# A change to a kernel

A Trainium2 kernel in raw Bass. Each change is traced through the code before it is run; then its result is given, and at the end why.

## The kernel

This version passes the check below. Parts that the changes do not touch are left out, as marked.

~~~python
import concourse.bass as bass
from concourse import mybir
from contextlib import ExitStack
def flamingo_layer_kernel(
    nc: bass.Bass,
    x_rows: bass.AP,
    ctx_cols: bass.AP,
    skip: bass.AP,
    g_xattn: bass.AP,
    g_ffn: bass.AP,
    k: bass.AP,
    router_w: bass.AP,
    gate_w: bass.AP,
    up_w: bass.AP,
    down_w: bass.AP,
    out: bass.AP,
):
    f32 = mybir.dt.float32
    f32r = mybir.dt.float32r
    i32 = mybir.dt.int32
    ALU = mybir.AluOpType
    ACT = mybir.ActivationFunctionType
    AX = mybir.AxisListType.X
    P = 128
    G, _, L = x_rows.shape
    H = k.shape[0]
    J = 8
    NB = P // (2 * J)
    LB = L // P
    COL = NB * J * J
    E, _, I = gate_w.shape
    IB = I // P
    TILES = G + E - 1
    EPS = 1e-5
    NOBODY = 2 * G * P
    KPAD = P + L
    CH = 4
    CW = LB * I // CH
    MW = CH * CW
    kpad = nc.dram_tensor("kpad", [H, KPAD], f32)
    strips = nc.dram_tensor("strips", [H, P, L], f32)
    x2_dram = nc.dram_tensor("x2_dram", [G, P, L], f32)
    xn2_dram = nc.dram_tensor("xn2_dram", [G, P, L], f32)
    sorted_x = nc.dram_tensor("sorted_x", [TILES * P, L + 1], f32)
    base = (nc.sbuf_base + 31) // 32 * 32
    place = [base]
    def put(name, shape, dt=f32, at=None):
        size = 4
        for n in shape[1:]:
            size *= n
        size = (size + 31) // 32 * 32
        if at is None:
            at = place
        t = nc.alloc_sbuf_tensor_at(name, shape, dt, offset=at[0])
        at[0] += size
        return t
    ident = put("ident", [P, P])
    ones = put("ones", [P, P])
# ... lines 59 to 61 left out
    bounds = put("bounds", [P, G])
    iota_t = put("iota_t", [P, TILES])
    tanh_x = put("tanh_x", [P, 1])
    tanh_f = put("tanh_f", [P, 1])
    logits = put("logits", [P, G, E])
    pos = put("pos", [P, G], i32)
    tile_q = put("tile_q", [1, TILES], i32)
    load_e = put("load_e", [1, E], i32)
    end_q = put("end_q", [1, E], i32)
    mark_pool = put("mark_pool", [P, 3])
    mark_dve = put("mark_dve", [P, 1])
    stats = put("stats", [P, 6])
    mv1 = put("mv1", [P, 2])
    ve1 = put("ve1", [P, 1])
    sd1 = put("sd1", [P, 1])
    rs1 = put("rs1", [P, 1])
    mv2 = put("mv2", [P, 2])
    ve2 = put("ve2", [P, 1])
    sd2 = put("sd2", [P, 1])
    rs2 = put("rs2", [P, 1])
    raw = put("raw", [P, CH, CW])
# ... lines 83 to 136 left out
    ends = [put(f"ends{n}", [P, E], f32, rt) for n in range(4)]
# ... lines 138 to 144 left out
    sel_end = put("sel_end", [P, E], f32, rt)
    last_q = put("last_q", [P, E], f32, rt)
    past = put("past", [P, TILES, E], f32, rt)
    tq_f = put("tq_f", [P, TILES], f32, rt)
    ctx = ExitStack()
    with ctx:
        def sem(name):
            return ctx.enter_context(nc.semaphore(name))
        psum = [ctx.enter_context(nc.psum_tensor(f"bank{n}", [P, 512], f32)) for n in range(4)]
        pairs = [ctx.enter_context(nc.psum_tensor(f"pair{n}", [P, 1024], f32)) for n in range(2)]
        y_bank = psum
        v_bank = pairs[0][:, 0:512]
        att_bank = pairs[0][:, 512:1024]
        x2T_bank = pairs[1][:, 0:512]
        log_bank = pairs[1][:, 512:512 + E]
        s_const = sem("s_const")
        s_kzero = sem("s_kzero")
        s_kcopy = sem("s_kcopy")
        s_strip = [sem(f"s_strip{n}") for n in range(3)]
        s_zfill = sem("s_zfill")
        s_small = sem("s_small")
        s_tanh = sem("s_tanh")
        s_x = [sem(f"s_x{n}") for n in range(2)]
        s_c = [sem(f"s_c{n}") for n in range(2)]
        s_cK = [sem(f"s_cK{n}") for n in range(2)]
        s_r = [sem(f"s_r{n}") for n in range(2)]
        s_t = sem("s_t")
        s_x2st = [sem(f"s_x2st{n}") for n in range(2)]
# ... lines 173 to 203 left out
        def wait(eng, s, value):
            if isinstance(value, int) and value <= 0:
                return
            eng.wait_ge(s, value)
        def stages(eng, body):
            body(0, 0, 0)
            body(1, 1, 0)
            with eng.Fori(1, G // 2 - 1) as pair:
                body(2 * pair, 0, pair)
                body(2 * pair + 1, 1, pair)
            body(G - 2, 0, G // 2 - 1)
            body(G - 1, 1, G // 2 - 1)
        def blk(g, size=1):
            if isinstance(g, int):
                return slice(g * size, (g + 1) * size)
            return bass.ds(g * size, size)
        def known(g, test):
            return test(g) if isinstance(g, int) else True
        s_ready = [sem(f"s_ready_{n}") for n in ("gate", "up", "down")]
# ... lines 223 to 228 left out
        def raw_chunk(kind, c):
            return raw[:, c, :] if kind < 2 else raw[:, c, :].rearrange("p (k n) -> p k n", k=2)
        GATE, UP, DOWN = range(3)
        def load_matrix(eng, kind, e, before=None, q_before=0):
            for c in range(CH):
                if before is not None:
                    eng.wait_ge(s_ready[before], q_before * CH + (c + 1))
                eng.dma_start(raw_chunk(kind, c), weight_chunk(kind, e, c)).then_inc(s_wraw[c], 16)
        def slot_parts(kind, slot, c):
            if kind == 2:
                return down_hi[:, c * CW:(c + 1) * CW], down_lo[:, c * CW:(c + 1) * CW]
            w = gate if kind == 0 else up
            o = slot * 2 * MW + c * CW
            return w[:, o:o + CW], w[:, o + MW:o + MW + CW]
        with nc.Block() as block:
            @block.sync
            def _(eng):
                def rows(dram, g):
                    return dram[blk(g), :, :].rearrange("o p n -> (o p) n")
                def load_x(g, u, n):
                    wait(eng, s_xn, g - 1)
                    eng.dma_start(x_in[:, u, :], rows(x_rows, g)).then_inc(s_x[u], 16)
                def load_cK(g, u):
                    wait(eng, s_kv, 2 * (g - 1))
                    wait(eng, s_skip, g - 1)
                    eng.dma_start(cK[:, u, :], rows(ctx_cols, g)).then_inc(s_cK[u], 16)
                def load_cT(g, u):
                    wait(eng, s_p, (g - 1) * 2 * LB)
                    wait(eng, s_skp, g - 1)
                    eng.dma_start(cT[:, u, :], rows(ctx_cols, g)).then_inc(s_c[u], 16)
                def strip_of(g):
                    return bass.AP(kpad, 2 * g * KPAD + P, [[KPAD, 2], [-1, P], [1, L]])
                STRIP_PARTS = [range(1), range(1, G // 2), range(G // 2, G)]
                def make_strips(part):
                    for a in STRIP_PARTS[part]:
                        eng.dma_start(strips[2 * a:2 * a + 2, :, :], strip_of(a)).then_inc(s_strip[part], 16)
                def load_t(g):
                    wait(eng, s_thi, g)
                    wait(eng, s_tlo, g)
                    part = 2 if not isinstance(g, int) or g >= G // 2 else min(g, 1)
                    eng.wait_ge(s_strip[part], 16 * len(STRIP_PARTS[part]))
                    eng.dma_start(t_raw[:, :, :], strips[blk(g, 2), :, :].rearrange("h p n -> p h n"))\
                       .then_inc(s_t, 16)
                def store_x2(g, u):
                    eng.wait_ge(s_x2, g + 1)
                    eng.dma_start(rows(x2_dram, g), x_res[:, u, :]).then_inc(s_x2st[u], 16)
                def store_xn2(g):
                    eng.wait_ge(s_xn2, g + 1)
                    eng.dma_start(rows(xn2_dram, g), xn2[:, :]).then_inc(s_xnst, 16)
                def stage(g, u, n):
                    if known(g, lambda g: g < G - 2):
                        load_x(g + 2, u, n)
                    if known(g, lambda g: g < G - 1):
                        load_cK(g + 1, 1 - u)
                    load_cT(g, u)
                    if known(g, lambda g: g < G - 1):
                        load_t(g + 1)
                    if known(g, lambda g: g >= 2):
                        store_x2(g - 2, u)
                        store_xn2(g - 2)
                        eng.wait_ge(s_x2st[u], 16 * n)
                    eng.dma_start(x_res[:, u, :], rows(x_rows, g)).then_inc(s_r[u], 16)
                    if isinstance(g, int) and g == 0:
                        make_strips(2)
                    if isinstance(g, int) and g == G - 2:
                        eng.wait_ge(s_const, 2)
                        load_matrix(eng, GATE, 0)
                        for t in range(TILES):
                            eng.dma_start(sorted_x[t * P:(t + 1) * P, :], fill[:, :]).then_inc(s_zfill, 16)
                eng.dma_start(kpad[:, P:KPAD], k).then_inc(s_kcopy, 16)
                load_x(0, 0, 0)
                eng.wait_ge(s_const, 1)
                eng.dma_start(kpad[:, 0:P], fill[0:H, 0:P]).then_inc(s_kzero, 16)
                load_x(1, 1, 0)
                load_cK(0, 0)
                eng.wait_ge(s_kcopy, 16)
                eng.wait_ge(s_kzero, 16)
                make_strips(0)
                load_t(0)
                make_strips(1)
                eng.dma_start(tanh_x[:, :], bass.AP(g_xattn.tensor, 0, [[0, P], [1, 1]])).then_inc(s_small, 16)
                eng.dma_start(tanh_f[:, :], bass.AP(g_ffn.tensor, 0, [[0, P], [1, 1]])).then_inc(s_small, 16)
                eng.dma_start(skip_b[:, :], bass.AP(skip.tensor, 0, [[0, P], [1, G * 2 * J]])).then_inc(s_small, 16)
                eng.dma_start(router[:, :, :], router_w.rearrange("(b p) e -> p b e", p=P)).then_inc(s_small, 16)
                stages(eng, stage)
                for g in (G - 2, G - 1):
                    store_x2(g, g % 2)
                    store_xn2(g)
                for u in range(2):
                    eng.wait_ge(s_x2st[u], 16 * (G // 2))
                eng.wait_ge(s_xnst, 16 * G)
                eng.wait_ge(s_zfill, 16 * TILES)
            @block.gpsimd
            def _(eng):
                nc.gpsimd.memset(fill[:, 0:L], 0.0).then_inc(s_const, 1)
                nc.gpsimd.memset(fill[:, L:L + 1], float(NOBODY)).then_inc(s_const, 1)
                nc.gpsimd.memset(ident[:, :], 0.0).then_inc(s_const, 1)
                nc.gpsimd.memset(ones[:, :], 1.0).then_inc(s_const, 1)
                eng.wait_ge(s_const, 4)
                nc.gpsimd.affine_select(out=ident[:, :], in_=ident[:, :], compare_op=ALU.not_equal, fill=1.0,
                                        base=0, pattern=[[-1, P]], channel_multiplier=1).then_inc(s_const, 1)
# ... lines 330 to 334 left out
                def outer(g, u, n, hh):
                    h = 2 * g + hh
                    if hh == 0:
                        eng.wait_ge(s_vT, g + 1)
                        eng.wait_ge(s_cK[u], 16 * (n + 1))
                    wait(eng, s_khi, h - 1)
                    wait(eng, s_klo, h - 1)
                    v = vT[:, u, :].rearrange("p (a r) -> p a r", r=2 * J)[:, :, hh * J:(hh + 1) * J]
                    c = cK[:, u, :].rearrange("p (a r) -> p a r", r=2 * J)[:, :, hh * J:(hh + 1) * J]
                    nc.gpsimd.tensor_tensor(
                        kv[:, hh, :].rearrange("p (a i j) -> p a i j", i=J, j=J),
                        v.unsqueeze(3).broadcast_to([P, LB * NB, J, J]),
                        c.unsqueeze(2).broadcast_to([P, LB * NB, J, J]), ALU.mult).then_inc(s_kv, 1)
                def skip_first(g, u):
                    a = LB * NB
                    wait(eng, s_skw, g)
                    wait(eng, s_skip, g)
                    s_g = skip_b[:, blk(g, 2 * J)]
                    nc.gpsimd.tensor_tensor(
                        vc[:, :].rearrange("p (a r) -> p a r", r=2 * J),
                        vT[:, u, :].rearrange("p (a r) -> p a r", r=2 * J),
                        s_g.unsqueeze(1).broadcast_to([P, a, 2 * J]), ALU.mult).then_inc(s_skv, 1)
                    eng.wait_ge(s_skv, g + 1)
                    nc.gpsimd.tensor_tensor(vc[:, :], vc[:, :], cK[:, u, :], ALU.mult).then_inc(s_skip, 1)
                def skip_last(g, u, n):
                    eng.wait_ge(s_skw, g + 1)
                    eng.wait_ge(s_c[u], 16 * (n + 1))
                    wait(eng, s_att, g - 1)
                    nc.gpsimd.tensor_tensor(
                        prod[:, u, J, :].rearrange("p (a h j) -> p a h j", h=2, j=J),
                        cT[:, u, :].rearrange("p (a h j) -> p a h j", h=2, j=J),
                        skip_w[:, :, :].unsqueeze(3).broadcast_to([P, LB * NB, 2, J]), ALU.mult)\
                        .then_inc(s_skp, 1)
                def add_pairs(g, u, hh):
                    eng.wait_ge(s_p, (2 * g + hh + 1) * LB)
                    terms = prod[:, u, 0:J, :].rearrange("p i (a r) -> p i a r", r=2 * J)[:, :, :, hh * J:(hh + 1) * J]
                    nc.gpsimd.tensor_tensor(terms[:, 0:J // 2], terms[:, 0:J // 2], terms[:, J // 2:J], ALU.add)\
                        .then_inc(s_add, 1)
                def before_conv(g, u, n):
                    outer(g, u, n, 0)
                    skip_first(g, u)
                    outer(g, u, n, 1)
                def stage(g, u, n):
                    if known(g, lambda g: g >= 1):
                        add_pairs(g - 1, 1 - u, 1)
                    skip_last(g, u, n)
                    if known(g, lambda g: g < G - 1):
                        before_conv(g + 1, 1 - u, n + u)
                    add_pairs(g, u, 0)
                eng.wait_ge(s_small, 64)
                before_conv(0, 0, 0)
                stages(eng, stage)
                add_pairs(G - 1, 1, 1)
            @block.scalar
            def _(act):
                def root1(g):
                    act.wait_ge(s_var1, g + 1)
                    nc.scalar.activation(sd1[:, :], ve1[:, :], ACT.Sqrt).then_inc(s_sd1, 1)
                def strip_hi(g, u):
                    act.wait_ge(s_t, 16 * (g + 1))
                    wait(act, s_y, (g - 1) * 2 * LB)
                    nc.scalar.activation(t_hi[:, u, :, :], t_raw[:, :, :], ACT.Copy).then_inc(s_thi, 1)
                def v_out(g, u):
                    act.wait_ge(s_vtr, g + 1)
                    wait(act, s_kv, 2 * (g - 1))
                    wait(act, s_skip, g - 1)
                    nc.scalar.activation(vT[:, u, :], v_bank, ACT.Copy).then_inc(s_vT, 1)
                def kv_high(g, u, hh):
                    h = 2 * g + hh
                    act.wait_ge(s_kv, h + 1)
                    wait(act, s_y, (h - 3) * LB)
                    nc.scalar.activation(kv_hi[:, u, hh, :], kv[:, hh, :], ACT.Copy).then_inc(s_khi, 1)
                def logits_out(g):
                    act.wait_ge(s_log, g + 1)
                    nc.scalar.activation(logits[:, blk(g), :].rearrange("p o e -> p (o e)"), log_bank, ACT.Copy)\
                        .then_inc(s_logc, 1)
                def root2(g):
                    act.wait_ge(s_var2, g + 1)
                    nc.scalar.activation(sd2[:, :], ve2[:, :], ACT.Sqrt).then_inc(s_sd2, 1)
# ... lines 414 to 418 left out
                def stage(g, u, n):
                    more = known(g, lambda g: g < G - 1)
                    before = known(g, lambda g: g >= 1)
                    if known(g, lambda g: g < G - 2):
                        root1(g + 2)
                    if more:
                        kv_high(g + 1, 1 - u, 0)
                    if known(g, lambda g: g >= 2):
                        logits_out(g - 2)
                    if before:
                        root2(g - 1)
                    if more:
                        strip_hi(g + 1, 1 - u)
                        kv_high(g + 1, 1 - u, 1)
                    if known(g, lambda g: g < G - 2):
                        v_out(g + 2, u)
                    if before:
                        xn2T_out(g - 1)
# ... lines 437 to 441 left out
                kv_high(0, 0, 0)
                act.wait_ge(s_small, 64)
                nc.scalar.activation(tanh_x[:, :], tanh_x[:, :], ACT.Tanh).then_inc(s_tanh, 1)
                nc.scalar.activation(tanh_f[:, :], tanh_f[:, :], ACT.Tanh).then_inc(s_tanh, 1)
# ... lines 446 to 452 left out
            def _(dve):
                def norm_first(src, mv, ve, done, steps, g):
# ... lines 455 to 458 left out
                    dve.wait_ge(steps, 3 * g + 2)
                    nc.vector.tensor_scalar(ve[:, :], mv[:, 1:2], EPS, None, ALU.add).then_inc(done, 1)
                def norm_last(dst, src, mv, sd, rs, s_sd, done, steps, g):
                    dve.wait_ge(s_sd, g + 1)
# ... lines 463 to 466 left out
                def ln1(g, u, n):
                    dve.wait_ge(s_x[u], 16 * (n + 1))
                    norm_first(x_in[:, u, :], mv1, ve1, s_var1, s_ln1, g)
                    wait(dve, s_vtr, g)
                    norm_last(xn[:, :], x_in[:, u, :], mv1, sd1, rs1, s_sd1, s_xn, s_ln1, g)
                def strip_lo(g, u):
                    dve.wait_ge(s_thi, g + 1)
                    wait(dve, s_y, (g - 1) * 2 * LB)
                    nc.vector.tensor_tensor(t_lo[:, u, :, :], t_raw[:, :, :], t_hi[:, u, :, :].bitcast(f32),
                                            ALU.subtract).then_inc(s_tlo, 1)
                def kv_low(g, u, hh):
                    h = 2 * g + hh
                    dve.wait_ge(s_khi, h + 1)
                    wait(dve, s_y, (h - 3) * LB)
                    nc.vector.tensor_tensor(kv_lo[:, u, hh, :], kv[:, hh, :], kv_hi[:, u, hh, :].bitcast(f32),
                                            ALU.subtract).then_inc(s_klo, 1)
                def product(g, u, n, hh, lb):
                    h = 2 * g + hh
                    if hh == 0 and lb == 0:
                        dve.wait_ge(s_c[u], 16 * (n + 1))
                        wait(dve, s_att, g - 1)
                    dve.wait_ge(s_y, h * LB + lb + 1)
                    c = cT[:, u, lb * P:(lb + 1) * P].rearrange("p (b r) -> p b r", r=2 * J)
                    c = c[:, :, hh * J:(hh + 1) * J].unsqueeze(3).broadcast_to([P, NB, J, J])
                    dst = prod[:, u, 0:J, lb * P:(lb + 1) * P].rearrange("p i (b r) -> p b i r", r=2 * J)
                    nc.vector.tensor_tensor(dst[:, :, :, hh * J:(hh + 1) * J],
                                            y_bank[lb][:, :].rearrange("p (b i j) -> p b i j", i=J, j=J),
                                            c, ALU.mult).then_inc(s_p, 1)
                def residual(g, u, n):
                    dve.wait_ge(s_att, g + 1)
# ... lines 497 to 500 left out
                def ln2_first(g, u):
                    dve.wait_ge(s_x2, g + 1)
                    norm_first(x_res[:, u, :], mv2, ve2, s_var2, s_ln2, g)
                def ln2_last(g, u):
                    wait(dve, s_x2tr, g)
                    wait(dve, s_xnst, 16 * g)
                    norm_last(xn2[:, :], x_res[:, u, :], mv2, sd2, rs2, s_sd2, s_xn2, s_ln2, g)
                def skip_sum(g):
                    dve.wait_ge(s_skip, g + 1)
                    wait(dve, s_skp, g)
                    nc.vector.tensor_reduce(skip_w[:, :, :],
                                            vc[:, :].rearrange("p (a h i) -> p a h i", h=2, i=J), AX, ALU.add)\
                        .then_inc(s_skw, 1)
                def stage(g, u, n):
                    more = known(g, lambda g: g < G - 1)
                    before = known(g, lambda g: g >= 1)
                    product(g, u, n, 0, 0)
                    product(g, u, n, 0, 1)
                    if known(g, lambda g: g < G - 2):
                        ln1(g + 2, u, n + 1)
                    product(g, u, n, 0, 2)
                    if before:
                        residual(g - 1, 1 - u, n - 1 + u)
                        ln2_first(g - 1, 1 - u)
                    product(g, u, n, 0, 3)
                    if before:
                        ln2_last(g - 1, 1 - u)
                    if more:
                        kv_low(g + 1, 1 - u, 0)
                        strip_lo(g + 1, 1 - u)
                    product(g, u, n, 1, 0)
                    product(g, u, n, 1, 1)
                    if more:
                        skip_sum(g + 1)
                    product(g, u, n, 1, 2)
                    if more:
                        kv_low(g + 1, 1 - u, 1)
                    product(g, u, n, 1, 3)
                ln1(0, 0, 0)
                ln1(1, 1, 0)
                strip_lo(0, 0)
                kv_low(0, 0, 0)
                skip_sum(0)
                kv_low(0, 0, 1)
                dve.wait_ge(s_tanh, 2)
                stages(dve, stage)
                residual(G - 1, 1, G // 2 - 1)
# ... lines 548 to 550 left out
            def _(pe):
                def transposes(bank, src, done):
                    for b in range(LB):
                        last = nc.tensor.transpose(bank[:, b * P:(b + 1) * P], src[:, b * P:(b + 1) * P],
                                                   ident[:, :])
                    last.then_inc(done, 1)
                def v_in(g):
                    pe.wait_ge(s_xn, g + 1)
                    wait(pe, s_vT, g)
                    transposes(v_bank, xn, s_vtr)
                def conv(g, u, hh, blocks):
                    h = 2 * g + hh
                    for lb in blocks:
# ... lines 564 to 568 left out
                        for mb in range(lb + 1):
                            d = lb - mb
                            for n, (t, v) in enumerate(((t_hi, kv_hi), (t_hi, kv_lo), (t_lo, kv_hi))):
                                last = nc.tensor.matmul(
                                    y_bank[lb][:, :], t[:, u, hh, d * P:(d + 1) * P],
                                    v[:, u, hh, mb * COL:(mb + 1) * COL],
                                    start=(mb == 0 and n == 0), stop=(mb == lb and n == 2))
                        last.then_inc(s_y, 1)
                def logits_of(g):
                    pe.wait_ge(s_xn2T, g + 1)
                    wait(pe, s_logc, g)
                    for b in range(LB):
                        last = nc.tensor.matmul(log_bank, xn2T[:, b, :], router[:, b, :],
                                                start=(b == 0), stop=(b == LB - 1))
                    last.then_inc(s_log, 1)
                def sum_heads(g, u):
                    pe.wait_ge(s_add, 2 * (g + 1))
# ... lines 586 to 588 left out
                    for lb in range(LB):
                        for i in terms:
                            last = nc.tensor.matmul(att_bank[:, lb * P:(lb + 1) * P],
                                                    prod[:, u, i, lb * P:(lb + 1) * P], ident[:, :],
                                                    start=(i == 0), stop=(i == J), is_transpose=True)
                    last.then_inc(s_att, 1)
                def x2_in(g):
                    pe.wait_ge(s_xn2, g + 1)
                    wait(pe, s_xn2T, g)
                    transposes(x2T_bank, xn2, s_x2tr)
                def stage(g, u, n):
                    before = known(g, lambda g: g >= 1)
                    conv(g, u, 0, (0, 1, 2))
                    if known(g, lambda g: g >= 2):
                        logits_of(g - 2)
                    if before:
                        sum_heads(g - 1, 1 - u)
                    conv(g, u, 0, (3,))
                    conv(g, u, 1, (0, 1, 2))
                    if known(g, lambda g: g < G - 2):
                        v_in(g + 2)
                    if before:
                        x2_in(g - 1)
                    conv(g, u, 1, (3,))
# ... lines 613 to 628 left out
        with nc.Block() as block:
            @block.sync
            def _(eng):
                for n in range(4):
                    q = G // 4
                    eng.dma_start(xn_all[:, n * q:(n + 1) * q, 0:L],
                                  xn2_dram[n * q:(n + 1) * q, :, :].rearrange("g p n -> p g n")).then_inc(s_xall[n], 16)
                load_matrix(eng, UP, 0, GATE, 0)
                load_matrix(eng, DOWN, 0, UP, 0)
            @block.scalar
            def _(act):
                for kind in (GATE, UP):
                    for c in range(CH):
                        act.wait_ge(s_wraw[c], 16 * (kind + 1))
                        nc.scalar.activation(slot_parts(kind, 0, c)[0], raw[:, c, :], ACT.Copy).then_inc(s_whi, 1)
            @block.tensor
            def _(pe):
                pe.wait_ge(s_hot, 1)
                flat = hot[:, :, :].rearrange("p g e -> p (g e)")
                nc.tensor.matmul(psum[0][:, 0:G * E], upper[:, :], flat, start=True, stop=True)
                nc.tensor.matmul(psum[1][:, 0:G * E], ones[:, :], flat, start=True, stop=True).then_inc(s_cnt, 1)
            @block.vector
            def _(dve):
                done = [0]
                def step(instruction):
                    done[0] += 1
                    instruction.then_inc(s_rt, 1)
                    dve.wait_ge(s_rt, done[0])
                V = nc.vector
# ... lines 658 to 678 left out
                step(V.tensor_reduce(n_tiles[:, :], over[:, :, :], AX, ALU.add))
                step(V.tensor_scalar(n_tiles[:, 0:1], n_tiles[:, 0:1], 1.0, None, ALU.max))
                step(V.tensor_scalar(used[:, :], n_tiles[:, :], 0.0, None, ALU.is_gt))
                step(V.tensor_copy(ends[0][:, :], n_tiles[:, :]))
                step(V.tensor_copy(ranks[0][:, :], used[:, :]))
                for n, shift in enumerate((1, 2, 4)):
                    for s in (ends, ranks):
                        V.tensor_copy(s[n + 1][:, 0:shift], s[n][:, 0:shift])
                        step(V.tensor_tensor(s[n + 1][:, shift:E], s[n][:, shift:E], s[n][:, 0:E - shift], ALU.add))
                end_e, rank_e = ends[3], ranks[3]
                step(V.tensor_tensor(base_e[:, :], end_e[:, :], n_tiles[:, :], ALU.subtract))
                step(V.tensor_scalar(base_e[:, :], base_e[:, :], float(P), None, ALU.mult))
                step(V.tensor_tensor(dst[:, :, :], src[:, :, :], total[:, :, :], ALU.subtract))
                step(V.tensor_tensor(dst[:, :, :], psum[0][:, 0:G * E].rearrange("p (g e) -> p g e", e=E),
                                     dst[:, :, :], ALU.add))
                step(V.tensor_tensor(dst[:, :, :], dst[:, :, :], base_e[:, :].unsqueeze(1).broadcast_to(ge), ALU.add))
                step(V.tensor_tensor(dst[:, :, :], dst[:, :, :], hot[:, :, :], ALU.mult))
                step(V.tensor_reduce(pos_f[:, :], dst[:, :, :], AX, ALU.add))
                V.tensor_copy(pos[:, :], pos_f[:, :]).then_inc(s_pos, 1)
                ee = [P, E, E]
                step(V.tensor_scalar(last_q[:, :], iota_e[:, :], rank_e[:, E - 1:E], -1.0, ALU.subtract, ALU.is_ge))
                step(V.tensor_scalar(last_q[:, :], last_q[:, :], float(TILES), None, ALU.mult))
                step(V.tensor_scalar(rank_e[:, :], rank_e[:, :], -1.0, None, ALU.add))
                step(V.tensor_tensor(match[:, :, :], rank_e[:, :].unsqueeze(1).broadcast_to(ee),
                                     iota_e[:, :].unsqueeze(2).broadcast_to(ee), ALU.is_equal))
                step(V.tensor_tensor(match[:, :, :], match[:, :, :], used[:, :].unsqueeze(1).broadcast_to(ee),
                                     ALU.mult))
                step(V.tensor_tensor(match2[:, :, :], match[:, :, :], iota_e[:, :].unsqueeze(1).broadcast_to(ee),
                                     ALU.mult))
                step(V.tensor_reduce(sel_e[:, :], match2[:, :, :], AX, ALU.add))
                step(V.tensor_tensor(match2[:, :, :], match[:, :, :], end_e[:, :].unsqueeze(1).broadcast_to(ee),
                                     ALU.mult))
                step(V.tensor_reduce(sel_end[:, :], match2[:, :, :], AX, ALU.add))
                step(V.tensor_tensor(sel_end[:, :], sel_end[:, :], last_q[:, :], ALU.max))
                te = [P, TILES, E]
                step(V.tensor_tensor(past[:, :, :], iota_t[:, :].unsqueeze(2).broadcast_to(te),
                                     sel_end[:, :].unsqueeze(1).broadcast_to(te), ALU.is_ge))
                step(V.tensor_reduce(tq_f[:, :], past[:, :, :], AX, ALU.add))
                V.tensor_copy(load_e[:, :], sel_e[0:1, :])
                V.tensor_copy(end_q[:, :], sel_end[0:1, :])
                V.tensor_copy(tile_q[:, :], tq_f[0:1, :]).then_inc(s_tab, 1)
                for kind in (GATE, UP):
                    for c in range(CH):
                        hi, lo = slot_parts(kind, 0, c)
                        dve.wait_ge(s_whi, kind * CH + c + 1)
                        V.tensor_tensor(lo, raw[:, c, :], hi.bitcast(f32), ALU.subtract).then_inc(s_ready[kind], 1)
            @block.gpsimd
            def _(eng):
                nc.gpsimd.iota(xn_all[:, :, L:L + 1], pattern=[[P, G]], base=0, channel_multiplier=1,
                               allow_small_or_imprecise_dtypes=True).then_inc(s_num, 1)
                eng.wait_ge(s_num, 1)
                eng.wait_ge(s_pos, 1)
                for g in range(G):
                    if g % (G // 4) == 0:
                        eng.wait_ge(s_xall[g // (G // 4)], 16)
                    nc.gpsimd.indirect_dma_start(
                        out=sorted_x[:, :], out_offset=bass.IndirectOffsetOnAxis(ap=pos[:, g:g + 1], axis=0),
                        in_=xn_all[:, g, :], in_offset=None).then_inc(s_scat[g], 16)
                for g in range(G):
                    eng.wait_ge(s_scat[g], 16)
# ... lines 739 to 742 left out
        s_xs = sem("s_xs")
# ... lines 744 to 755 left out
        s_ys = sem("s_ys")
        s_next = sem("s_next")
        s_held = sem("s_held")
        s_ids = sem("s_ids")
        s_clean = sem("s_clean")
        s_x2s = sem("s_x2s")
        s_add = sem("s_add_y")
        s_out = sem("s_out")
        FIRST = 5
        def tiles(eng, body):
            body(0)
            with eng.Fori(1, TILES - 2) as t:
                body(t)
            body(TILES - 2)
            body(TILES - 1)
        def flat(t):
            return t[:, :, :].rearrange("p b t -> p (b t)")
        with nc.Block() as block:
            @block.sync
            def _(eng):
                def expert(q):
                    return eng.value_load(load_e[0:1, blk(q)], min_val=0, max_val=E - 1)
                second_e = expert(1)
                load_matrix(eng, GATE, second_e, DOWN, 0)
                load_matrix(eng, UP, second_e, GATE, 1)
                def load_three(q, before, q_before):
                    ahead = expert(q + 2)
                    load_matrix(eng, GATE, ahead, before, q_before)
                    load_matrix(eng, UP, ahead, GATE, q + 2)
                    load_matrix(eng, DOWN, expert(q + 1), UP, q + 2)
                load_three(0, UP, 1)
                with eng.Fori(1, E - 2) as q:
                    load_three(q, DOWN, q)
                load_matrix(eng, DOWN, expert(E - 1), DOWN, E - 2)
            @block.vector
            def _(dve):
                def split_matrix(kind, slot, count):
                    for c in range(CH):
                        hi, lo = slot_parts(kind, slot, c)
                        dve.wait_ge(s_wraw[c], (count + 1) * 16)
                        nc.vector.tensor_copy(hi, raw[:, c, :]).then_inc(s_whi, 1)
                        dve.wait_ge(s_whi, count * CH + (c + 1))
                        nc.vector.tensor_tensor(lo, raw[:, c, :], hi.bitcast(f32), ALU.subtract)\
                            .then_inc(s_ready[kind], 1)
                split_matrix(DOWN, 0, 2)
                split_matrix(GATE, 1, 3)
                split_matrix(UP, 1, 4)
                with dve.Fori(0, E // 2 - 1) as pair:
                    for u in range(2):
                        q = 2 * pair + u
                        end = dve.value_load(end_q[0:1, blk(q)], min_val=1, max_val=TILES)
                        dve.wait_ge(s_gate, end)
                        split_matrix(GATE, u, 3 * q + FIRST)
                        dve.wait_ge(s_up, end)
                        split_matrix(UP, u, 3 * q + (FIRST + 1))
                        dve.wait_ge(s_down, end)
                        split_matrix(DOWN, 0, 3 * q + (FIRST + 2))
                end = dve.value_load(end_q[0:1, E - 2:E - 1], min_val=1, max_val=TILES)
                dve.wait_ge(s_down, end)
                split_matrix(DOWN, 0, 3 * E - 1)
            @block.scalar
            def _(act):
                def load(t):
                    act.dma_start(xs[:, :], sorted_x[blk(t, P), :]).then_inc(s_xs, 16)
                def x_parts(t):
                    act.wait_ge(s_xtr, t + 1)
                    nc.scalar.activation(flat(xT_hi), x_bank[:, :], ACT.Copy)
                    wait(act, s_xlo, t)
                    nc.scalar.activation(xT_raw[:, :], x_bank[:, :], ACT.Copy).then_inc(s_xT, 1)
                def out_tile(t):
                    act.wait_ge(s_down, t + 1)
                    wait(act, s_out, 16 * t)
                    nc.scalar.activation(ys[:, :], out_bank[:, :], ACT.Copy, scale=tanh_f[:, 0:1]).then_inc(s_ys, 1)
                def tile(t):
                    act.wait_ge(s_gate, t + 1)
                    nc.scalar.activation(hid[:, :], gate_bank[:, :], ACT.Silu).then_inc(s_silu, 1)
                    act.wait_ge(s_up, t + 1)
                    wait(act, s_hlo, t)
                    nc.scalar.activation(mid[:, :], up_bank[:, :], ACT.Copy).then_inc(s_upc, 1)
                    if known(t, lambda t: t < TILES - 1):
                        x_parts(t + 1)
                    if known(t, lambda t: t > 0):
                        out_tile(t - 1)
                    if known(t, lambda t: t < TILES - 2):
                        act.wait_ge(s_next, t + 2)
                        load(t + 2)
                    act.wait_ge(s_htr, t + 1)
                    act.wait_ge(s_hid, t + 1)
                    for n in range(2):
                        nc.scalar.activation(hT_hi[:, n * LB:(n + 1) * LB, :].rearrange("p b t -> p (b t)"),
                                             h_bank[n][:, :], ACT.Copy)
                    for n in range(2):
                        last = nc.scalar.activation(mid[:, n * 512:(n + 1) * 512], h_bank[n][:, :], ACT.Copy)
                    last.then_inc(s_hT, 1)
                load(0)
                x_parts(0)
                act.wait_ge(s_next, 1)
                load(1)
                tiles(act, tile)
                out_tile(TILES - 1)
            @block.gpsimd
            def _(eng):
                one = ones[:, 0:1]
                def after(place, *waits):
                    for s, value in waits:
                        wait(eng, s, value)
                    nc.gpsimd.tensor_tensor(mark_pool[:, place:place + 1], one, one, ALU.mult)
                def low_x(t):
                    eng.wait_ge(s_xT, t + 1)
                    nc.gpsimd.tensor_tensor(flat(xT_lo), xT_raw[:, :], flat(xT_hi).bitcast(f32), ALU.subtract)\
                        .then_inc(s_xlo, 1)
                    wait(eng, s_held, t)
                    nc.gpsimd.tensor_tensor(id_next[:, :], xs[:, L:L + 1], one, ALU.mult).then_inc(s_next, 1)
                def out_rows(t):
                    eng.wait_ge(s_ys, t + 1)
                    eng.wait_ge(s_x2s, 16 * (t + 1))
                    nc.gpsimd.tensor_tensor(ys[:, :], ys[:, :], x2s[:, :], ALU.add).then_inc(s_add, 1)
                    after(0, (s_add, t + 1))
                    nc.gpsimd.indirect_dma_start(
                        out=out.rearrange("g p n -> (g p) n"),
                        out_offset=bass.IndirectOffsetOnAxis(ap=id_rows[:, 0:1], axis=0),
                        in_=ys[:, :], in_offset=None, bounds_check=G * P - 1, oob_is_err=False).then_inc(s_out, 16)
                def tile(t):
                    eng.wait_ge(s_next, t + 1)
                    nc.gpsimd.tensor_tensor(id_held[:, :], id_next[:, :], one, ALU.mult).then_inc(s_held, 1)
                    eng.wait_ge(s_silu, t + 1)
                    eng.wait_ge(s_upc, t + 1)
                    nc.gpsimd.tensor_tensor(hid[:, :], hid[:, :], mid[:, :], ALU.mult).then_inc(s_hid, 1)
                    if known(t, lambda t: t < TILES - 1):
                        low_x(t + 1)
                    if known(t, lambda t: t > 0):
                        out_rows(t - 1)
                    eng.wait_ge(s_hT, t + 1)
                    nc.gpsimd.tensor_tensor(flat(hT_lo), mid[:, :], flat(hT_hi).bitcast(f32), ALU.subtract)\
                        .then_inc(s_hlo, 1)
                    after(1, (s_held, t + 1), (s_out, 16 * t))
                    nc.gpsimd.tensor_copy(id_rows[:, :], id_held[:, :]).then_inc(s_ids, 1)
                    after(2, (s_ids, t + 1))
                    nc.gpsimd.indirect_dma_start(
                        out=x2s[:, :], out_offset=None, in_=x2_dram[:, :, :].rearrange("g p n -> (g p) n"),
                        in_offset=bass.IndirectOffsetOnAxis(ap=id_rows[:, 0:1], axis=0),
                        bounds_check=G * P - 1, oob_is_err=False).then_inc(s_x2s, 16)
                nc.gpsimd.memset(x2s[:, :], 0.0).then_inc(s_clean, 1)
                eng.wait_ge(s_clean, 1)
                low_x(0)
                tiles(eng, tile)
                out_rows(TILES - 1)
                eng.wait_ge(s_out, 16 * TILES)
            @block.tensor
            def _(pe):
                def expert_of(t):
                    return pe.value_load(tile_q[0:1, blk(t)], min_val=0, max_val=E - 1)
                def x_in_array(t):
                    pe.wait_ge(s_xs, 16 * (t + 1))
                    wait(pe, s_xT, t)
                    for b in range(LB):
                        last = nc.tensor.transpose(x_bank[:, b * P:(b + 1) * P], xs[:, b * P:(b + 1) * P],
                                                   ident[:, :])
                    last.then_inc(s_xtr, 1)
                def project(bank, weights, slot, done):
                    for half in range(I // 512):
                        for b in range(LB):
                            hi = slot * (2 * MW) + (b * I + half * 512)
                            lo = slot * (2 * MW) + (MW + b * I + half * 512)
                            for n, (a, o) in enumerate(((xT_hi, hi), (xT_hi, lo), (xT_lo, hi))):
                                last = nc.tensor.matmul(bank[:, half * 512:(half + 1) * 512], a[:, b, :],
                                                        weights[:, bass.ds(o, 512)],
                                                        start=(b == 0 and n == 0), stop=(b == LB - 1 and n == 2))
                    last.then_inc(done, 1)
                def down(t):
                    q = expert_of(t)
                    pe.wait_ge(s_hlo, t + 1)
                    wait(pe, s_ys, t)
                    for b in range(IB):
                        if b % 2 == 0:
                            pe.wait_ge(s_ready[DOWN], q * CH + (b // 2 + 1))
                        for n, (a, w) in enumerate(((hT_hi, down_hi), (hT_hi, down_lo), (hT_lo, down_hi))):
                            last = nc.tensor.matmul(out_bank[:, :], a[:, b, :], w[:, b * 512:(b + 1) * 512],
                                                    start=(b == 0 and n == 0), stop=(b == IB - 1 and n == 2))
                    last.then_inc(s_down, 1)
                def tile(t):
                    q = expert_of(t)
                    slot = q % 2
                    pe.wait_ge(s_xlo, t + 1)
                    wait(pe, s_silu, t)
                    pe.wait_ge(s_ready[GATE], (q + 1) * CH)
                    project(gate_bank, gate, slot, s_gate)
                    wait(pe, s_upc, t)
                    pe.wait_ge(s_ready[UP], (q + 1) * CH)
                    project(up_bank, up, slot, s_up)
                    if known(t, lambda t: t < TILES - 1):
                        x_in_array(t + 1)
                    if known(t, lambda t: t > 0):
                        down(t - 1)
                    pe.wait_ge(s_hid, t + 1)
                    wait(pe, s_hT, t)
                    for b in range(IB):
                        last = nc.tensor.transpose(h_bank[b // LB][:, (b % LB) * P:(b % LB + 1) * P],
                                                   hid[:, b * P:(b + 1) * P], ident[:, :])
                    last.then_inc(s_htr, 1)
                x_in_array(0)
                tiles(pe, tile)
                down(TILES - 1)
_NAMES = {
    "x_rows": "x", "ctx_cols": "ctx_2048", "skip": "fside_S2_0", "g_xattn": "g_xattn", "g_ffn": "g_ffn",
    "k": "L0_xattn_k", "router_w": "L0_ffn_router_w", "gate_w": "L0_ffn_gate_w", "up_w": "L0_ffn_up_w",
    "down_w": "L0_ffn_down_w",
}
def kernel(**inputs):
    import numpy as np
    import concourse.bacc as bacc
    from concourse import mybir as mb
    from concourse.bass_utils import run_bass_kernel_spmd
    nb, d, length = inputs["x"].shape
    groups = d // 16
    def by_group(a):
        a = np.asarray(a).reshape(nb, groups, 16, length).transpose(1, 0, 2, 3)
        return a.reshape(groups, nb * 16, length)
    arrays = {n: np.asarray(inputs[m]) for n, m in _NAMES.items()}
    arrays["x_rows"] = by_group(inputs["x"])
# ... lines 976 to 979 left out
    for name, a in arrays.items():
        arrays[name] = a = np.ascontiguousarray(a)
        args.append(nc.dram_tensor(name, a.shape, mb.dt.from_np(a.dtype), kind="ExternalInput").ap())
    args.append(nc.dram_tensor("out", arrays["x_rows"].shape, mb.dt.float32, kind="ExternalOutput").ap())
# ... lines 984 to 987 left out
~~~

## The check

Each version is built for the chip and then run in the instruction-level simulator with its race detector on. The run must end, and the outputs must be finite and agree with the reference within bounds. A version can fail by a data race, a semaphore race, a deadlock, NaN or inf, wrong values, a read of memory that it has not written, or a refusal by the build. The simulator fills memory that was never written with NaN and refuses most reads of bytes that still belong to an earlier tile. The race detector takes semaphore waits and drains, with what follows from them, as order. Queue order serves between TensorE's matmuls and transposes, except in the row-tile case below; on another engine it does not order a compute instruction's write after an earlier compute instruction's read, whatever the distance. It also counts as data races, when nothing orders them, two engines on one PSUM bank and 32-partition quadrant, reads included; two matmuls from different row tiles of one tiling mode into one bank and quadrant; and two Pool instructions in which different Q7 cores both read or both write the same 16 partitions, the cores being counted from each operand's start partition. A wait on an engine's compute instruction covers its earlier compute instructions. Most reads of SBUF or PSUM bytes last written under another tensor's name are refused, padding included.

## Change 1, to the kernel above

~~~diff
--- before.py
+++ after.py
@@ -41,7 +41,7 @@
     strips = nc.dram_tensor("strips", [H, P, L], f32)
     x2_dram = nc.dram_tensor("x2_dram", [G, P, L], f32)
     xn2_dram = nc.dram_tensor("xn2_dram", [G, P, L], f32)
-    sorted_x = nc.dram_tensor("sorted_x", [TILES * P, L + 1], f32)
+    sorted_x = nc.dram_tensor("sorted_x", [(TILES + 2) * P, L + 1], f32)
     base = (nc.sbuf_base + 31) // 32 * 32
     place = [base]
     def put(name, shape, dt=f32, at=None):
@@ -70,6 +70,7 @@
     end_q = put("end_q", [1, E], i32)
     mark_pool = put("mark_pool", [P, 3])
     mark_dve = put("mark_dve", [P, 1])
+    n_used = put("n_used", [1, 2], i32)
     stats = put("stats", [P, 6])
     mv1 = put("mv1", [P, 2])
     ve1 = put("ve1", [P, 1])
@@ -160,7 +161,7 @@
         s_const = sem("s_const")
         s_kzero = sem("s_kzero")
         s_kcopy = sem("s_kcopy")
-        s_strip = [sem(f"s_strip{n}") for n in range(3)]
+        s_strip = [sem(f"s_strip{n}") for n in range(4)]
         s_zfill = sem("s_zfill")
         s_small = sem("s_small")
         s_tanh = sem("s_tanh")
@@ -258,14 +259,14 @@
                     eng.dma_start(cT[:, u, :], rows(ctx_cols, g)).then_inc(s_c[u], 16)
                 def strip_of(g):
                     return bass.AP(kpad, 2 * g * KPAD + P, [[KPAD, 2], [-1, P], [1, L]])
-                STRIP_PARTS = [range(1), range(1, G // 2), range(G // 2, G)]
+                STRIP_PARTS = [range(1), range(1, 2), range(2, G // 2), range(G // 2, G)]
                 def make_strips(part):
                     for a in STRIP_PARTS[part]:
                         eng.dma_start(strips[2 * a:2 * a + 2, :, :], strip_of(a)).then_inc(s_strip[part], 16)
                 def load_t(g):
                     wait(eng, s_thi, g)
                     wait(eng, s_tlo, g)
-                    part = 2 if not isinstance(g, int) or g >= G // 2 else min(g, 1)
+                    part = 3 if not isinstance(g, int) or g >= G // 2 else min(g, 2)
                     eng.wait_ge(s_strip[part], 16 * len(STRIP_PARTS[part]))
                     eng.dma_start(t_raw[:, :, :], strips[blk(g, 2), :, :].rearrange("h p n -> p h n"))\
                        .then_inc(s_t, 16)
@@ -288,12 +289,12 @@
                         store_xn2(g - 2)
                         eng.wait_ge(s_x2st[u], 16 * n)
                     eng.dma_start(x_res[:, u, :], rows(x_rows, g)).then_inc(s_r[u], 16)
-                    if isinstance(g, int) and g == 0:
-                        make_strips(2)
+                    if isinstance(g, int) and g < 2:
+                        make_strips(2 + g)
                     if isinstance(g, int) and g == G - 2:
                         eng.wait_ge(s_const, 2)
                         load_matrix(eng, GATE, 0)
-                        for t in range(TILES):
+                        for t in range(TILES + 2):
                             eng.dma_start(sorted_x[t * P:(t + 1) * P, :], fill[:, :]).then_inc(s_zfill, 16)
                 eng.dma_start(kpad[:, P:KPAD], k).then_inc(s_kcopy, 16)
                 load_x(0, 0, 0)
@@ -305,11 +306,11 @@
                 eng.wait_ge(s_kzero, 16)
                 make_strips(0)
                 load_t(0)
-                make_strips(1)
                 eng.dma_start(tanh_x[:, :], bass.AP(g_xattn.tensor, 0, [[0, P], [1, 1]])).then_inc(s_small, 16)
                 eng.dma_start(tanh_f[:, :], bass.AP(g_ffn.tensor, 0, [[0, P], [1, 1]])).then_inc(s_small, 16)
                 eng.dma_start(skip_b[:, :], bass.AP(skip.tensor, 0, [[0, P], [1, G * 2 * J]])).then_inc(s_small, 16)
                 eng.dma_start(router[:, :, :], router_w.rearrange("(b p) e -> p b e", p=P)).then_inc(s_small, 16)
+                make_strips(1)
                 stages(eng, stage)
                 for g in (G - 2, G - 1):
                     store_x2(g, g % 2)
@@ -317,7 +318,7 @@
                 for u in range(2):
                     eng.wait_ge(s_x2st[u], 16 * (G // 2))
                 eng.wait_ge(s_xnst, 16 * G)
-                eng.wait_ge(s_zfill, 16 * TILES)
+                eng.wait_ge(s_zfill, 16 * (TILES + 2))
             @block.gpsimd
             def _(eng):
                 nc.gpsimd.memset(fill[:, 0:L], 0.0).then_inc(s_const, 1)
@@ -372,6 +373,8 @@
                         .then_inc(s_add, 1)
                 def before_conv(g, u, n):
                     outer(g, u, n, 0)
+                    if isinstance(g, int) and g == 0:
+                        eng.wait_ge(s_small, 64)
                     skip_first(g, u)
                     outer(g, u, n, 1)
                 def stage(g, u, n):
@@ -381,7 +384,6 @@
                     if known(g, lambda g: g < G - 1):
                         before_conv(g + 1, 1 - u, n + u)
                     add_pairs(g, u, 0)
-                eng.wait_ge(s_small, 64)
                 before_conv(0, 0, 0)
                 stages(eng, stage)
                 add_pairs(G - 1, 1, 1)
@@ -533,9 +535,9 @@
                     if more:
                         skip_sum(g + 1)
                     product(g, u, n, 1, 2)
+                    product(g, u, n, 1, 3)
                     if more:
                         kv_low(g + 1, 1 - u, 1)
-                    product(g, u, n, 1, 3)
                 ln1(0, 0, 0)
                 ln1(1, 1, 0)
                 strip_lo(0, 0)
@@ -697,7 +699,7 @@
                 V.tensor_copy(pos[:, :], pos_f[:, :]).then_inc(s_pos, 1)
                 ee = [P, E, E]
                 step(V.tensor_scalar(last_q[:, :], iota_e[:, :], rank_e[:, E - 1:E], -1.0, ALU.subtract, ALU.is_ge))
-                step(V.tensor_scalar(last_q[:, :], last_q[:, :], float(TILES), None, ALU.mult))
+                step(V.tensor_scalar(last_q[:, :], last_q[:, :], end_e[:, E - 1:E], None, ALU.mult))
                 step(V.tensor_scalar(rank_e[:, :], rank_e[:, :], -1.0, None, ALU.add))
                 step(V.tensor_tensor(match[:, :, :], rank_e[:, :].unsqueeze(1).broadcast_to(ee),
                                      iota_e[:, :].unsqueeze(2).broadcast_to(ee), ALU.is_equal))
@@ -716,6 +718,8 @@
                 step(V.tensor_reduce(tq_f[:, :], past[:, :, :], AX, ALU.add))
                 V.tensor_copy(load_e[:, :], sel_e[0:1, :])
                 V.tensor_copy(end_q[:, :], sel_end[0:1, :])
+                V.tensor_copy(n_used[:, 0:1], end_e[0:1, E - 1:E])
+                V.tensor_scalar(n_used[:, 1:2], end_e[0:1, E - 1:E], -1.0, None, ALU.add)
                 V.tensor_copy(tile_q[:, :], tq_f[0:1, :]).then_inc(s_tab, 1)
                 for kind in (GATE, UP):
                     for c in range(CH):
@@ -763,11 +767,13 @@
         s_out = sem("s_out")
         FIRST = 5
         def tiles(eng, body):
+            in_use = eng.value_load(n_used[0:1, 0:1], min_val=G, max_val=TILES)
+            last = eng.value_load(n_used[0:1, 1:2], min_val=G - 1, max_val=TILES - 1)
             body(0)
-            with eng.Fori(1, TILES - 2) as t:
-                body(t)
-            body(TILES - 2)
-            body(TILES - 1)
+            with eng.Fori(1, TILES) as t:
+                with eng.If(t < in_use):
+                    body(t)
+            return last
         def flat(t):
             return t[:, :, :].rearrange("p b t -> p (b t)")
         with nc.Block() as block:
@@ -832,13 +838,11 @@
                     act.wait_ge(s_up, t + 1)
                     wait(act, s_hlo, t)
                     nc.scalar.activation(mid[:, :], up_bank[:, :], ACT.Copy).then_inc(s_upc, 1)
-                    if known(t, lambda t: t < TILES - 1):
-                        x_parts(t + 1)
+                    x_parts(t + 1)
                     if known(t, lambda t: t > 0):
                         out_tile(t - 1)
-                    if known(t, lambda t: t < TILES - 2):
-                        act.wait_ge(s_next, t + 2)
-                        load(t + 2)
+                    act.wait_ge(s_next, t + 2)
+                    load(t + 2)
                     act.wait_ge(s_htr, t + 1)
                     act.wait_ge(s_hid, t + 1)
                     for n in range(2):
@@ -851,8 +855,9 @@
                 x_parts(0)
                 act.wait_ge(s_next, 1)
                 load(1)
-                tiles(act, tile)
-                out_tile(TILES - 1)
+                last_tile = tiles(act, tile)
+                act.wait_ge(s_xs, 16 * last_tile + 48)
+                out_tile(last_tile)
             @block.gpsimd
             def _(eng):
                 one = ones[:, 0:1]
@@ -881,8 +886,7 @@
                     eng.wait_ge(s_silu, t + 1)
                     eng.wait_ge(s_upc, t + 1)
                     nc.gpsimd.tensor_tensor(hid[:, :], hid[:, :], mid[:, :], ALU.mult).then_inc(s_hid, 1)
-                    if known(t, lambda t: t < TILES - 1):
-                        low_x(t + 1)
+                    low_x(t + 1)
                     if known(t, lambda t: t > 0):
                         out_rows(t - 1)
                     eng.wait_ge(s_hT, t + 1)
@@ -898,9 +902,9 @@
                 nc.gpsimd.memset(x2s[:, :], 0.0).then_inc(s_clean, 1)
                 eng.wait_ge(s_clean, 1)
                 low_x(0)
-                tiles(eng, tile)
-                out_rows(TILES - 1)
-                eng.wait_ge(s_out, 16 * TILES)
+                last_tile = tiles(eng, tile)
+                out_rows(last_tile)
+                eng.wait_ge(s_out, 16 * (last_tile + 1))
             @block.tensor
             def _(pe):
                 def expert_of(t):
@@ -943,8 +947,7 @@
                     wait(pe, s_upc, t)
                     pe.wait_ge(s_ready[UP], (q + 1) * CH)
                     project(up_bank, up, slot, s_up)
-                    if known(t, lambda t: t < TILES - 1):
-                        x_in_array(t + 1)
+                    x_in_array(t + 1)
                     if known(t, lambda t: t > 0):
                         down(t - 1)
                     pe.wait_ge(s_hid, t + 1)
@@ -954,8 +957,8 @@
                                                    hid[:, b * P:(b + 1) * P], ident[:, :])
                     last.then_inc(s_htr, 1)
                 x_in_array(0)
-                tiles(pe, tile)
-                down(TILES - 1)
+                last_tile = tiles(pe, tile)
+                down(last_tile)
 _NAMES = {
     "x_rows": "x", "ctx_cols": "ctx_2048", "skip": "fside_S2_0", "g_xattn": "g_xattn", "g_ffn": "g_ffn",
     "k": "L0_xattn_k", "router_w": "L0_ffn_router_w", "gate_w": "L0_ffn_gate_w", "up_w": "L0_ffn_up_w",
~~~

### Trace

1. The diff, hunk by hunk.
- `sorted_x` grows to `(TILES + 2) * P` rows. New SBUF tensor `n_used` [1, 2] i32, 32 bytes. `s_strip` gets a fourth semaphore.
- `STRIP_PARTS` has four parts; `load_t` picks among them; parts 2 and 3 are issued in stages 0 and 1.
- The fill loop and the `s_zfill` wait count `TILES + 2`. `make_strips(1)` moves after the `s_small` DMAs.
- Pool's `wait_ge(s_small, 64)` moves behind `outer(0, 0, 0, 0)`.
- DVE runs `product(g, u, n, 1, 3)` before `kv_low(g + 1, 1 - u, 1)`.
- `last_q` is scaled by `end_e[:, E - 1:E]`; two DVE writes fill `n_used`.
- `tiles` runs `body(t)` under `If(t < in_use)` and returns `last`. The guards on `x_parts`, `load`, `low_x`, `x_in_array` go. The tails use `last_tile`; ACT gains an `s_xs` wait.

G is not printed; the numbers below take G = 16 and E = 8 (shifts 1, 2, 4), so TILES = 23. U stands for `end_e[E - 1]`.

2. Strips. Does a `load_t` wait for a part issued later on the sync queue? `load_t(0)` waits `s_strip[0]` ≥ 16. Stage 0 runs `load_t(1)`: part 1, 16, issued just before `stages`. Stage 1 runs `load_t(2)`: part 2, 16·6 = 96, issued at the end of stage 0. The loop's `load_t(3)` takes part 3, 16·8 = 128, issued at the end of stage 1. Strips 3 to 7 belong to part 2, whose full count this engine awaited in stage 1. Stage 14 runs `load_t(15)`, part 3. Every wait is a full count. Only G = 4 would send `load_t(2)` to part 3 too early, a size at which `Fori(1, G // 2 - 1)` would be empty.

3. `s_small`. `outer(0, 0, 0, 0)` reads `vT` and `cK` only. `skip_first(0, 0)`, the first reader of `skip_b`, now directly follows the wait. `router` is read by `logits_of` after `s_xn2T`, an ACT count behind `act.wait_ge(s_small, 64)`; `xn2T_out` is left out, but its calls follow that line. All four readers stay behind 64.

4. DVE swap. Can `product(g, 1, 3)` depend on the delayed `kv_low`, which brings `s_klo` to 2g + 4? It waits for `conv(g, u, 1, (3,))`. Ahead of that on PE, `v_in(g + 2)` needs `ln1(g + 2)` and `v_out(g + 1)`, and `x2_in(g - 1)` needs `ln2_last(g - 1)` and `xn2T_out(g - 2)`; the DVE parts come earlier in the stage, the ACT parts in stage g − 1. On Pool, `wait(eng, s_klo, h - 1)` asks 2g + 4 only at h = 2g + 5, in stage g + 1. The waits of `conv` are left out. The two instructions share no buffer and each keeps its own waits, so no cycle or lost order shows.

5. Routing values. Tokens number G·P, so U ≥ 16. With `n_tiles[:, 0:1]` forced to at least 1, U ≤ G + E − 1 = 23, inside both `value_load` ranges. Take U = 20 with six experts used: `last_q` is 20 for q ≥ 5, and `sel_end[5..7]` = 20. For t ≤ 19, `tq_f` counts ends ≤ t and is at most 5. For t ≥ 20 it is 8, above `max_val=E - 1`. Is it loaded there? `expert_of` runs for t < `in_use`, for `t - 1`, and for `last_tile` = 19: never. The pointer scalar `end_e` was written under `step`, whose `dve.wait_ge(s_rt, done[0])` supplies the semaphore that the Trainium skill, "VectorE: DVE Perf Modes", names among the cures for a stale same-engine read after write.

6. `n_used`. The two writes hit different elements of partition 0, each with one SBUF input, converting whole numbers to i32 in SBUF. Neither increments. What orders them before the loads on ACT, Pool and PE? Later DVE instructions increment `s_ready[UP]`, and the sync queue awaits 1 to 4 in `load_matrix(eng, DOWN, 0, UP, 0)`; a wait on an engine's compute instruction covers its earlier compute instructions. The block boundary passes this on: `load(0)` reads the scattered rows with no wait of its own, so that boundary is already an ordering point. Both elements are written before any read.

7. DVE and sync in the last block. For q = 5, `end` = 20: `s_gate` and `s_up` reach 20 in `tile(19)`, `s_down` in `down(19)`. That call needs `s_ready[DOWN]` up to 5·4 + 4 = 24, given at q = 4 after `s_down` reaches `end_q[4]` ≤ 19. The final `dve.wait_ge(s_down, end)` asks 20 as well. All are reachable, and PE needs none of the later splits.

8. Prefetch chain. `tile(0)`: `x_in_array(1)` waits `s_xs` ≥ 32; `x_parts(1)`, `low_x(1)`, then `load(2)` after `s_next` ≥ 2. `tile(10)`: `s_xs` ≥ 192, `load(12)` after `s_next` ≥ 12. `tile(19)`: `x_in_array(20)` waits 336 for `load(20)`; `low_x(20)` waits `s_xT` ≥ 21 and `s_held` ≥ 20, reached at the top of Pool's `tile(19)`; `load(21)` follows `s_next` ≥ 21. Each overwrite of `xs` thus follows the transposes (`s_xtr`, `s_xT`, `s_next`) and the id read, with one DMA on `s_xs` in flight. Loads 0 to 21 give 352 = 16·19 + 48, matching the new wait.

9. Bounds and unwritten rows. At U = 23, `load(24)` reads rows 3072 to 3199 of 3200. The fill writes all 25 tiles, and `s_zfill` ≥ 400 is awaited before the scatter block. Tile 20's `NOBODY` ids reach `id_next` but never `id_held`. Every token sits below tile U, so each `out` row is still scattered.

10. Overwrites by the extra trip. `x_parts(20)` writes `xT_hi` after `s_gate` and `s_up` ≥ 20, and `xT_raw` after `s_xlo` ≥ 20. `low_x(20)` writes `xT_lo` behind `s_upc` ≥ 20. `x_in_array(20)` writes `x_bank` behind `wait(pe, s_xT, t)` = 20, so ACT's reads of that bank have ended.

11. Tails. `down(19)` waits `s_hlo` ≥ 20 and `s_ys` ≥ 19. `out_tile(19)` waits `s_down` ≥ 20 and `s_out` ≥ 304. `out_rows(19)` waits `s_ys` ≥ 20 and `s_x2s` ≥ 320, with `id_rows` from `tile(19)`. The closing wait is 320, twenty scatters. Trips 20 to 22 are skipped on all three engines, which read the same word. On `eng.If` over two register values and on registers held across `Fori`, the Trainium skill does not say; nothing printed shows a refusal.

12. Weighing. No fault was found in the printed lines. The riskiest new access is `load(t + 2)` past the last used tile: the 25-tile fill under `eng.wait_ge(s_zfill, 16 * (TILES + 2))` writes those rows, `act.wait_ge(s_next, t + 2)` orders the overwrite of `xs`, and `act.wait_ge(s_xs, 16 * last_tile + 48)` collects the last DMA. The remaining doubt is the build of the register-driven branch and waits, then the unseen waits of `conv`. The version is expected to pass.

Verdict before the run: it passes the check (chance of passing: 75 in 100).

### Result

The version passed the check.

## Why change 1 passed

A near version failed with a semaphore race:

~~~text
SemaphoreRace: The program ends on core 0 but no engine of the core is ordered after these semaphore increments. Wait for each on core 0 before the program ends (a plain Pool drain also waits for Pool's own DMAs):
  semaphore $184 s_xs: Activation (I-2891) (incremented it to 336)
~~~

From that version to this one:

~~~diff
--- before.py
+++ after.py
@@ -857,4 +857,5 @@
                 load(1)
                 last_tile = tiles(act, tile)
+                act.wait_ge(s_xs, 16 * last_tile + 48)
                 out_tile(last_tile)
             @block.gpsimd
~~~

The weakest place is the look-ahead load that lost its guard. Every trip now runs `load(t + 2)`, and each load adds 16 to `s_xs`. The only other waiter is `pe.wait_ge(s_xs, 16 * (t + 1))` in `x_in_array`, last called with `last_tile + 1`, so it asks for 16·last_tile + 32. The loads of tiles 0 to `last_tile + 2` reach 16·last_tile + 48, which leaves one DMA that TensorE never awaits.

The rule comes from the message: some engine must be ordered after every DMA's increment before the program ends. The near version left `s_xs` at 336, which is 21 loads. That fits `last_tile` = 18, with TensorE's last wait at 320. I-2891 is likely that final `load`. The added `act.wait_ge(s_xs, 16 * last_tile + 48)` asks for exactly 336.

In the passing kernel the guard `t < TILES - 2` protected these lines: the last load was tile `TILES - 1`, which `x_in_array` awaited.

The Trainium skill, "DMA: Bandwidth & Descriptors", says only a DMA's full increment shows its data has landed. The chip: not run.

The trace in hindsight. The forecast was right. Step 8 decided it: its count of 22 loads, 352 = 16·19 + 48, matches the new wait, and step 12 named that line as collecting the last DMA.

G = 16 and E = 8 were assumed and U = 20 was an example; the near version's 336 points to U = 19. Step 3 rested on the left-out `xn2T_out`, step 4 on the left-out waits of `conv`, and step 6 on the block boundary as an ordering point. The pass settles these in the simulator, along with the build of `eng.If(t < in_use)` and the register-valued waits. Step 9's case of all tiles in use: not run.

To carry over. When a change removes the end guards from a prefetching loop, count each DMA semaphore's final value and check that some engine waits for that full value before the program ends, even where the prefetched data is never read.
